# Attention and feed-forward layer over convolved audio tokens in float32

A Trainium2 kernel in raw Bass, and a series of changes to it. Each change is traced through the code, then its result is given.

The kernel drives five engine queues by hand and orders them only with semaphores. The sync queue loads pairs of batches and stores results, Pool and the vector engine run a three-tap convolution, and the tensor engine projects the result into the token space. For each batch the tensor queue then does transposes, scores, softmax transposes and value products, while the scalar queue copies PSUM banks out and applies exponentials, and the vector queue does maxima, statistics and residual adds. Most of the eight PSUM banks are shared between phases, and many SBUF operands have two copies selected by batch or pair parity. A last phase normalises again, applies two triangular-masked weight matrices with a GELU between them, and adds the residual.

## The inputs

The reference program's inputs, by name, type and shape:

~~~text
x: float32 [16, 64, 250]
L0_tok_conv_w: float32 [64, 1, 3]
L0_tok_conv_b: float32 [64]
L0_tok_lin_w: float32 [128, 64]
L0_tok_lin_b: float32 [128]
L0_tok_emb: float32 [64, 128]
L0_tok_ln_g: float32 [128]
L0_tok_ln_b: float32 [128]
L0_attn_kernel: float32 [3, 128, 128]
L0_ffn_W1: float32 [128, 128]
L0_ffn_b1: float32 [128]
L0_ffn_W2: float32 [128, 128]
L0_ffn_b2: float32 [128]
~~~

## The kernel

This version passes the check below.

~~~python
from contextlib import ExitStack
import concourse.bass as bass
from concourse import mybir
ALU = mybir.AluOpType
ACT = mybir.ActivationFunctionType
AX_X = mybir.AxisListType.X
F32 = mybir.dt.float32
BF16 = mybir.dt.bfloat16
EPS = 1e-5
SCORE_SCALE = 1.0 / 64 ** 0.5
def audio_tower(nc, x, tok_pack, emb_pack, weights, rows, out):
    NB, C, T = x.shape
    D = out.shape[2]
    H = T // 2
    NP = NB // 2
    DV = D + 1
    BIG = float(4 * T)
    x_pairs = x.rearrange("(k h) c t -> k (h c) t", h=2)
    out_pairs = out.rearrange("(j b) (a p) d -> j p (b a) d", b=2, p=H)
    with ExitStack() as ctx:
        def sb(name, shape, dt=F32):
            return ctx.enter_context(nc.sbuf_tensor(name, shape, dt))
        def sem(name):
            return ctx.enter_context(nc.semaphore(name))
        def bank(name):
            return ctx.enter_context(nc.psum_tensor(name, [128, 512], F32))
        bank_x = [bank("bank_x0"), bank("bank_x1")]
        bank_np, bank_v, bank_s0, bank_s1, bank_at, bank_o = (
            bank("bank_" + n) for n in ("np", "v", "s0", "s1", "at", "o"))
        x_ps = [t[0:H, 0:2 * D].rearrange("p (a d) -> p a d", a=2) for t in bank_x]
        n1t_ps = bank_np[:, 0:T]
        p_ps = bank_np[:, 0:T]
        v_ps = bank_v[0:H, 0:2 * D].rearrange("p (a d) -> p a d", a=2)
        s_ps = [t[0:H, 0:2 * T].rearrange("p (a t) -> p a t", a=2) for t in (bank_s0, bank_s1)]
        at_ps = bank_at[0:H, 0:2 * T].rearrange("p (c s) -> p c s", c=2)
        o_ps = bank_o[0:H, 0:2 * (D + 2)].rearrange("p (a d) -> p a d", a=2)
        sums_ps = bank_o[0:H, 260:260 + T]
        t2_ps = [t[:, 0:2 * T] for t in bank_x]
        f1_ps = [bank_s0[:, 0:2 * T], bank_v[:, 0:2 * T]]
        y_ps = [t[0:H, :].rearrange("p (n d) -> p n d", d=D) for t in (bank_np, bank_at)]
        tok_w = sb("tok_w", [128, D + 4])
        lin_t = tok_w[:, 0:D]
        conv_b = tok_w[:, D + 3:D + 4]
        lin_c = sb("lin_c", [128, D])
        lin_mean = sb("lin_mean", [128, 1])
        emb_b = sb("emb_b", [C + 1, D])
        emb_mean = sb("emb_mean", [C + 1, 1])
        emb_c = sb("emb_c", [C + 1, D])
        mean_w = sb("mean_w", [C + 1, H])
        cb = sb("cb", [C + 1, D])
        cb_rest = sb("cb_rest", [C + 1, D])
        cb_rest2 = sb("cb_rest2", [C + 1, D])
        cb_hi = sb("cb_hi", [C + 1, D], BF16)
        cb_mid = sb("cb_mid", [C + 1, D], BF16)
        cb_rows = sb("cb_rows", [C + 1, D], BF16)
        warm = sb("warm", [128, 64], BF16)
        ones_b = sb("ones_b", [C + 1, H], BF16)
        w_sb = sb("w_sb", [128, 5 * D + 1])
        wq_t, wk_t, w_v, w1_t, w2_t = (w_sb[:, n * D:(n + 1) * D] for n in range(5))
        b1_col = w_sb[:, 5 * D:5 * D + 1]
        qk_w = sb("qk_w", [128, D])
        rows_sb = sb("rows_sb", [H, 3 * D])
        gamma = rows_sb[:, 0:D]
        beta_4, b2_4 = (rows_sb[:, n * D:(n + 1) * D].unsqueeze(1).broadcast_to((H, 4, D)) for n in (1, 2))
        ones_f = sb("ones_f", [H, H])
        ident = sb("ident", [128, 128])
        neg_half = sb("neg_half", [H, 4])
        eps = sb("eps", [H, 4])
        neg_one = sb("neg_one", [H, 4])
        one = sb("one", [H, 4])
        token_row = sb("token_row", [H, T])
        token_col = sb("token_col", [H, 2])
        x_head = sb("x_head", [128, 4, T + 2])
        x_slot = sb("x_slot", [128, T + 2])
        tap0 = sb("tap0", [128, T])
        tap01 = sb("tap01", [128, T])
        xc = sb("xc", [128, T])
        squared = sb("squared", [H, 4, D])
        var_x = sb("var_x", [H, 4])
        var_x_eps = sb("var_x_eps", [H, 4])
        rstd_x = sb("rstd_x", [H, 4])
        scaled = sb("scaled", [H, 4, D])
        h_all = sb("h_all", [H, NB, 2 * D])
        h_pairs = h_all[:, :, :].rearrange("p (k b) d -> p k (b d)", b=2)
        h_tiles = h_all[:, :, :].rearrange("p (k b) (a d) -> p k (b a) d", b=2, a=2)
        hb_all = sb("hb_all", [H, NP, 4, D])
        bn1 = sb("bn1", [H, 4, 6])
        mv1 = sb("mv1", [H, 4, 2])
        var1_eps = sb("var1_eps", [H, 4])
        neg_mean1 = sb("neg_mean1", [H, 4])
        rstd1 = sb("rstd1", [H, 4])
        shift1 = sb("shift1", [H, 4])
        n1 = [sb(f"n1_{p}", [H, 2, D]) for p in range(2)]
        n1t = [sb(f"n1t{p}", [128, T]) for p in range(2)]
        pt = [sb(f"pt{p}", [128, T]) for p in range(2)]
        v_sb = [sb(f"v{p}", [H, 2, DV]) for p in range(2)]
        neg_max = [sb(f"neg_max{p}", [H, 2]) for p in range(2)]
        a_sb = [sb(f"a{p}", [H, 2, T]) for p in range(2)]
        at_sb = [sb(f"at{p}", [H, 2, T]) for p in range(2)]
        row_sum = sb("row_sum", [H, 2])
        sum_diag = sb("sum_diag", [H, T])
        least = sb("least", [H, 1])
        cand0 = sb("cand0", [H, T])
        cand = sb("cand", [H, T])
        c0 = sb("c0", [H, 1])
        keep = sb("keep", [H, 2])
        rinv = sb("rinv", [H, 2])
        rinv_keep = sb("rinv_keep", [H, 2])
        bn2 = sb("bn2", [H, 4, 6])
        mv2 = sb("mv2", [H, 4, 2])
        var2_eps = sb("var2_eps", [H, 4])
        mean2 = sb("mean2", [H, NP, 4])
        rstd2 = sb("rstd2", [H, NP, 4])
        n2 = [sb(f"n2_{p}", [H, 4, D]) for p in range(2)]
        n2t = [sb(f"n2t{p}", [128, 2 * T]) for p in range(2)]
        g_sb = [sb(f"g{p}", [128, 2 * T]) for p in range(2)]
        landed_head = [sem(f"landed_x{k}") for k in range(4)]
        landed_x, landed_tok, landed_emb, landed_w, landed_rows, out_done = (
            sem(n) for n in ("landed_x", "landed_tok", "landed_emb", "landed_w", "landed_rows", "out_done"))
        pads_zeroed, roots_consts, ident_zeroed, ident_ready, ones_ready, v_ones, iota_ready, tri_ready = (
            sem(n) for n in ("pads_zeroed", "roots_consts", "ident_zeroed", "ident_ready", "ones_ready",
                             "v_ones", "iota_ready", "tri_ready"))
        mean_w_ready, lin_centred, emb_centred, cb_mm, cb_ready, setup_step, qk_mm, qk_ready = (
            sem(n) for n in ("mean_w_ready", "lin_centred", "emb_centred", "cb_mm", "cb_ready", "setup_step",
                             "qk_mm", "qk_ready"))
        means_step, warm_ready = sem("means_step"), sem("warm_ready")
        tap0_ready, tap01_ready, conv_ready = (
            sem(n) for n in ("tap0_ready", "tap01_ready", "conv_ready"))
        xvar_ready, xvar_eps_ready, rstd_x_ready, x_scaled, h_ready = (
            sem(n) for n in ("xvar_ready", "xvar_eps_ready",
                             "rstd_x_ready", "x_scaled", "h_ready"))
        bn1_ready, stats1, eps1_ready, negm1_ready, rstd1_ready, shift1_ready, hb_ready = (
            sem(n) for n in ("bn1_ready", "stats1", "eps1_ready", "negm1_ready", "rstd1_ready",
                             "shift1_ready", "hb_ready"))
        stats2, eps2_ready, mean2_ready, rstd2_ready = (
            sem(n) for n in ("stats2", "eps2_ready", "mean2_ready", "rstd2_ready"))
        n2_ready, t2_mm, n2t_ready, f1_mm, gelu_ready, y_mm, y_ready = (
            sem(n) for n in ("n2_ready", "t2_mm", "n2t_ready", "f1_mm", "gelu_ready", "y_mm", "y_ready"))
        x_mm, n1_ready, n1t_mm, n1t_ready, p_mm, p_ready, v_mm, v_ready = (
            sem(n) for n in ("x_mm", "n1_ready", "n1t_mm", "n1t_ready", "p_mm", "p_ready", "v_mm", "v_ready"))
        s_mm, max_ready, exp_ready, at_mm, at_ready, o_mm, rinv_ready, keep_applied, resid_ready, bn2_ready = (
            sem(n) for n in ("s_mm", "max_ready", "exp_ready", "at_mm", "at_ready", "o_mm", "rinv_ready",
                             "keep_applied", "resid_ready", "bn2_ready"))
        sums_diagonal, sums_spread, sums_used = (
            sem(n) for n in ("sums_diagonal", "sums_spread", "sums_used"))
        def after(value, first):
            return not isinstance(value, int) or value >= first
        WARM = (12, 3, 3, 3)
        block = ctx.enter_context(nc.Block())
        @block.sync
        def _(sp):
            sp.dma_start(x_head[:, 0, 1:T + 1], x_pairs[0]).then_inc(landed_head[0], 16)
            sp.dma_start(x_head[:, 1, 1:T + 1], x_pairs[1]).then_inc(landed_head[1], 16)
            sp.dma_start(w_sb[:, :], weights).then_inc(landed_w, 16)
            sp.dma_start(x_head[:, 2, 1:T + 1], x_pairs[2]).then_inc(landed_head[2], 16)
            sp.dma_start(x_head[:, 3, 1:T + 1], x_pairs[3]).then_inc(landed_head[3], 16)
            sp.dma_start(x_slot[:, 1:T + 1], x_pairs[4]).then_inc(landed_x, 16)
            with sp.Fori(5, NP) as k:
                sp.wait_ge(conv_ready, k)
                sp.dma_start(x_slot[:, 1:T + 1], x_pairs[k]).then_inc(landed_x, 16)
            with sp.Fori(0, NP) as j:
                sp.wait_ge(y_ready, j + 1)
                sp.dma_start(out_pairs[j], hb_all[:, j, :, :]).then_inc(out_done, 16)
            sp.wait_ge(out_done, 16 * NP)
        @block.gpsimd
        def _(pool):
            def first_tap(src):
                pool.tensor_scalar(tap0[:, :], src[:, 0:T], tok_w[:, D:D + 1], conv_b,
                                   ALU.mult, ALU.add).then_inc(tap0_ready, 1)
            def root_x(pair, par=0, m=2):
                tiles, done = slice(2 * par, 2 * par + 2 * m), 2 * pair + par + m
                pool.wait_ge(xvar_ready, 2 * done)
                pool.tensor_tensor(var_x_eps[:, tiles], var_x[:, tiles], eps[:, tiles], ALU.add)\
                    .then_inc(xvar_eps_ready, m)
                pool.wait_ge(xvar_eps_ready, done)
                pool.tensor_tensor(rstd_x[:, tiles], var_x_eps[:, tiles], neg_half[:, tiles], ALU.pow)\
                    .then_inc(rstd_x_ready, m)
            def root_1(pair, par=0, m=2):
                tiles, done = slice(2 * par, 2 * par + 2 * m), 2 * pair + par + m
                pool.wait_ge(stats1, done)
                pool.tensor_tensor(var1_eps[:, tiles], mv1[:, tiles, 1], eps[:, tiles], ALU.add).then_inc(eps1_ready, m)
                pool.tensor_tensor(neg_mean1[:, tiles], mv1[:, tiles, 0], neg_one[:, tiles], ALU.mult)\
                    .then_inc(negm1_ready, m)
                pool.wait_ge(eps1_ready, done)
                if after(done, 3):
                    pool.wait_ge(n1_ready, done - 2)
                pool.tensor_tensor(rstd1[:, tiles], var1_eps[:, tiles], neg_half[:, tiles], ALU.pow)\
                    .then_inc(rstd1_ready, m)
                pool.wait_ge(negm1_ready, done)
                pool.wait_ge(rstd1_ready, done)
                pool.tensor_tensor(shift1[:, tiles], neg_mean1[:, tiles], rstd1[:, tiles], ALU.mult)\
                    .then_inc(shift1_ready, m)
            def root_2(k):
                pool.wait_ge(stats2, k + 1)
                pool.tensor_tensor(var2_eps[:, :], mv2[:, :, 1], eps[:, :], ALU.add).then_inc(eps2_ready, 1)
                pool.tensor_tensor(mean2[:, k, :], mv2[:, :, 0], one[:, :], ALU.mult).then_inc(mean2_ready, 1)
                pool.wait_ge(eps2_ready, k + 1)
                pool.tensor_tensor(rstd2[:, k, :], var2_eps[:, :], neg_half[:, :], ALU.pow).then_inc(rstd2_ready, 1)
            def add_beta(k):
                pool.wait_ge(x_scaled, 2 * k + 2)
                pool.tensor_tensor(h_tiles[:, k, :, :], scaled[:, :, :], beta_4, ALU.add).then_inc(h_ready, 2)
            def add_b2(k):
                pool.wait_ge(resid_ready, 2 * k + 2)
                pool.tensor_tensor(hb_all[:, k, :, :], h_tiles[:, k, :, :], b2_4, ALU.add).then_inc(hb_ready, 1)
            pool.memset(x_head[:, :, 0:1], 0.0).then_inc(pads_zeroed, 1)
            pool.memset(x_head[:, :, T + 1:T + 2], 0.0).then_inc(pads_zeroed, 1)
            pool.memset(x_slot[:, 0:1], 0.0).then_inc(pads_zeroed, 1)
            pool.memset(x_slot[:, T + 1:T + 2], 0.0).then_inc(pads_zeroed, 1)
            pool.memset(neg_half[:, :], -0.5).then_inc(roots_consts, 1)
            pool.memset(eps[:, :], EPS).then_inc(roots_consts, 1)
            pool.memset(neg_one[:, :], -1.0).then_inc(roots_consts, 1)
            pool.memset(one[:, :], 1.0).then_inc(roots_consts, 1)
            pool.memset(ident[:, :], 0.0).then_inc(ident_zeroed, 1)
            for p in range(2):
                pool.memset(v_sb[p][:, :, D:DV], 1.0).then_inc(v_ones, 1)
            pool.wait_ge(ident_zeroed, 1)
            pool.affine_select(out=ident[:, :], in_=ident[:, :], compare_op=ALU.not_equal, fill=1.0,
                               base=0, pattern=[[-1, 128]], channel_multiplier=1).then_inc(ident_ready, 1)
            pool.wait_ge(pads_zeroed, 4)
            pool.wait_ge(landed_tok, 16)
            pool.wait_ge(landed_head[0], 16)
            first_tap(x_head[:, 0, :])
            pool.iota(token_row[:, :], pattern=[[1, T]], base=0, channel_multiplier=0,
                      allow_small_or_imprecise_dtypes=True).then_inc(iota_ready, 1)
            pool.iota(token_col[:, :], pattern=[[H, 2]], base=0, channel_multiplier=1,
                      allow_small_or_imprecise_dtypes=True).then_inc(iota_ready, 1)
            pool.wait_ge(tap01_ready, 1)
            pool.wait_ge(landed_head[1], 16)
            first_tap(x_head[:, 1, :])
            pool.wait_ge(roots_consts, 4)
            root_x(0, 0, 1)
            root_x(0, 1, 1)
            root_1(0, 0, 1)
            root_x(1, 0, 1)
            root_1(0, 1, 1)
            pool.wait_ge(tap01_ready, 2)
            pool.wait_ge(landed_head[2], 16)
            first_tap(x_head[:, 2, :])
            root_x(1, 1, 1)
            root_1(1, 0, 1)
            pool.wait_ge(landed_head[3], 16)
            pool.wait_ge(tap01_ready, 3)
            first_tap(x_head[:, 3, :])
            root_1(1, 1, 1)
            pool.wait_ge(landed_w, 16)
            for w in (w1_t, w2_t):
                pool.affine_select(out=w, in_=w, compare_op=ALU.is_ge, fill=0.0, base=0,
                                   pattern=[[1, D]], channel_multiplier=-1).then_inc(tri_ready, 1)
            root_x(2)
            pool.wait_ge(landed_rows, 16)
            add_beta(2)
            pool.wait_ge(landed_x, 16)
            pool.wait_ge(tap01_ready, 4)
            first_tap(x_slot)
            with pool.Fori(1, NP - 4) as k:
                root_1(k + 1)
                root_x(k + 2)
                pool.wait_ge(landed_x, 16 * k + 16)
                pool.wait_ge(tap01_ready, k + 4)
                add_beta(k + 2)
                first_tap(x_slot)
                root_2(k - 1)
            for k in range(NP - 4, NP - 2):
                root_1(k + 1)
                root_x(k + 2)
                add_beta(k + 2)
                root_2(k - 1)
            root_1(NP - 1)
            root_2(NP - 3)
            add_b2(0)
            add_b2(1)
            root_2(NP - 2)
            add_b2(2)
            root_2(NP - 1)
            with pool.Fori(3, NP) as k:
                add_b2(k)
        @block.tensor
        def _(pe):
            def turn_n1(b, par):
                pe.wait_ge(n1_ready, b + 1)
                if after(b, 1):
                    pe.wait_ge(p_ready, b)
                for a in range(2):
                    last = nc.tensor.transpose(n1t_ps[:, a * H:(a + 1) * H], n1[par][:, a, :], ident[0:H, 0:H])
                last.then_inc(n1t_mm, 1)
            def queries(b, par):
                pe.wait_ge(n1t_ready, b + 1)
                nc.tensor.matmul(p_ps, qk_w[:, :], n1t[par][:, :], start=True, stop=True).then_inc(p_mm, 1)
            def values(b, par):
                if after(b, 1):
                    pe.wait_ge(v_ready, b)
                for a in range(2):
                    last = nc.tensor.matmul(v_ps[:, a, :], n1t[par][:, a * H:(a + 1) * H], w_v,
                                            start=True, stop=True)
                last.then_inc(v_mm, 1)
            def scores(b, par):
                pe.wait_ge(p_ready, b + 1)
                for a in range(2):
                    last = nc.tensor.matmul(s_ps[par][:, a, :], pt[par][:, a * H:(a + 1) * H], n1t[par][:, :],
                                            start=True, stop=True)
                last.then_inc(s_mm, 1)
            def turn_a(b, par):
                pe.wait_ge(exp_ready, b + 1)
                if after(b, 1):
                    pe.wait_ge(at_ready, b)
                for a in range(2):
                    for c in range(2):
                        last = nc.tensor.transpose(at_ps[:, c, a * H:(a + 1) * H],
                                                   a_sb[par][:, a, c * H:(c + 1) * H], ident[0:H, 0:H])
                last.then_inc(at_mm, 1)
            def attend(b, par):
                pe.wait_ge(at_ready, b + 1)
                pe.wait_ge(v_ready, b + 1)
                if after(b, 1):
                    pe.wait_ge(resid_ready, b)
                for a in range(2):
                    for c in range(2):
                        last = nc.tensor.matmul(o_ps[:, a, 0:DV], at_sb[par][:, c, a * H:(a + 1) * H],
                                                v_sb[par][:, c, :], start=(c == 0), stop=(c == 1))
                last.then_inc(o_mm, 1)
            def project(pair, pars=(0, 1)):
                pe.wait_ge(conv_ready, pair + 1)
                pe.wait_ge(x_scaled, 2 * pair + pars[-1] - 1)
                for a in range(2):
                    for par in pars:
                        half = slice(par * C, (par + 1) * C)
                        nc.tensor.matmul(x_ps[par][:, a, :], xc[half, a * H:(a + 1) * H], lin_c[half, :],
                                         start=True, stop=False)
                    for par in pars:
                        last = nc.tensor.matmul(x_ps[par][:, a, :], ones_b[:, 0:H], cb_rows[:, :],
                                                start=False, stop=True)
                        if a == 1:
                            last.then_inc(x_mm, 1)
            def keep_warm(count):
                for _ in range(count):
                    nc.tensor.matmul(bank_o[0:64, :], warm[:, :], warm[:, :].unsqueeze(1).broadcast_to((128, 8, 64)),
                                     start=True, stop=True)
            pe.wait_ge(warm_ready, 1)
            keep_warm(WARM[0])
            pe.wait_ge(ones_ready, 2)
            pe.wait_ge(mean_w_ready, 2)
            pe.wait_ge(emb_centred, 1)
            nc.tensor.matmul(bank_s0[0:H, 0:D], mean_w[:, :], emb_c[:, :], start=True, stop=True)\
                .then_inc(cb_mm, 1)
            emb_twice = emb_c[:, :].unsqueeze(1).broadcast_to((C + 1, 2, D))
            for par in range(2):
                nc.tensor.matmul(x_ps[par], mean_w[:, :], emb_twice, start=True, stop=False)
            pe.wait_ge(lin_centred, 1)
            pe.wait_ge(conv_ready, 1)
            for par in range(2):
                half = slice(par * C, (par + 1) * C)
                for a in range(2):
                    last = nc.tensor.matmul(x_ps[par][:, a, :], xc[half, a * H:(a + 1) * H], lin_c[half, :],
                                            start=False, stop=(a == 1))
                last.then_inc(x_mm, 1)
            pe.wait_ge(landed_w, 16)
            nc.tensor.matmul(bank_v[:, 0:D], wq_t, wk_t, start=True, stop=True).then_inc(qk_mm, 1)
            pe.wait_ge(cb_ready, 3)
            keep_warm(WARM[1])
            project(1, (0,))
            keep_warm(WARM[2])
            project(1, (1,))
            keep_warm(WARM[3])
            pe.wait_ge(ident_ready, 1)
            turn_n1(0, 0)
            pe.wait_ge(qk_ready, 1)
            queries(0, 0)
            values(0, 0)
            scores(0, 0)
            turn_n1(1, 1)
            queries(1, 1)
            values(1, 1)
            turn_a(0, 0)
            scores(1, 1)
            project(2)
            turn_n1(2, 0)
            pe.wait_ge(sums_diagonal, 1)
            nc.tensor.matmul(sums_ps, ones_f[:, :], sum_diag[:, :], start=True, stop=True).then_inc(sums_spread, 1)
            pe.wait_ge(sums_used, 1)
            pe.wait_ge(v_ones, 2)
            attend(0, 0)
            with pe.Fori(1, NP - 2) as k:
                project(k + 2)
                queries(2 * k, 0)
                values(2 * k, 0)
                turn_a(2 * k - 1, 1)
                scores(2 * k, 0)
                turn_n1(2 * k + 1, 1)
                attend(2 * k - 1, 1)
                queries(2 * k + 1, 1)
                values(2 * k + 1, 1)
                turn_a(2 * k, 0)
                scores(2 * k + 1, 1)
                turn_n1(2 * k + 2, 0)
                attend(2 * k, 0)
            for b in range(NB - 4, NB - 1):
                queries(b, b % 2)
                values(b, b % 2)
                turn_a(b - 1, 1 - b % 2)
                scores(b, b % 2)
                turn_n1(b + 1, 1 - b % 2)
                attend(b - 1, 1 - b % 2)
            def turn_n2(j, par):
                pe.wait_ge(n2_ready, j + 1)
                if after(j, 2):
                    pe.wait_ge(n2t_ready, j - 1)
                for n in range(4):
                    last = nc.tensor.transpose(t2_ps[par][:, n * H:(n + 1) * H], n2[par][:, n, :], ident[0:H, 0:H])
                last.then_inc(t2_mm, 1)
            def up(j, par):
                pe.wait_ge(n2t_ready, j + 1)
                if after(j, 2):
                    pe.wait_ge(gelu_ready, j - 1)
                nc.tensor.matmul(f1_ps[par], w1_t, n2t[par][:, :], start=True, stop=True).then_inc(f1_mm, 1)
            def down(j, par):
                pe.wait_ge(gelu_ready, j + 1)
                for n in range(4):
                    last = nc.tensor.matmul(y_ps[par][:, n, :], g_sb[par][:, n * H:(n + 1) * H], w2_t,
                                            start=True, stop=True)
                last.then_inc(y_mm, 1)
            queries(NB - 1, 1)
            values(NB - 1, 1)
            turn_a(NB - 2, 0)
            scores(NB - 1, 1)
            turn_n2(0, 0)
            attend(NB - 2, 0)
            pe.wait_ge(tri_ready, 2)
            turn_n2(1, 1)
            up(0, 0)
            turn_a(NB - 1, 1)
            attend(NB - 1, 1)
            up(1, 1)
            turn_n2(2, 0)
            down(0, 0)
            with pe.Fori(1, NP // 2 - 1) as m:
                turn_n2(2 * m + 1, 1)
                up(2 * m, 0)
                down(2 * m - 1, 1)
                turn_n2(2 * m + 2, 0)
                up(2 * m + 1, 1)
                down(2 * m, 0)
            turn_n2(NP - 1, 1)
            up(NP - 2, 0)
            down(NP - 3, 1)
            up(NP - 1, 1)
            pe.wait_ge(y_ready, NP - 3)
            down(NP - 2, 0)
            pe.wait_ge(y_ready, NP - 2)
            down(NP - 1, 1)
        @block.scalar
        def _(act):
            act.dma_start(tok_w[:, :], tok_pack).then_inc(landed_tok, 16)
            act.dma_start(emb_b[:, :], emb_pack).then_inc(landed_emb, 16)
            act.dma_start(rows_sb[:, :], rows.broadcast_to((H, 3 * D))).then_inc(landed_rows, 16)
            def squares(n):
                nc.scalar.activation(squared[:, n, :], x_ps[n // 2][:, n % 2, :], ACT.Square, scale=float(D) ** -0.5,
                                     accum_out=var_x[:, n:n + 1]).then_inc(xvar_ready, 1)
            def normalize_1(pair, par):
                act.wait_ge(shift1_ready, 2 * pair + 1 + par)
                if after(pair, 1):
                    act.wait_ge(n1t_mm, 2 * pair + par - 1)
                for a in range(2):
                    n = 2 * par + a
                    last = nc.scalar.activation(n1[par][:, a, :], h_pairs[:, pair, n * D:(n + 1) * D], ACT.Identity,
                                                bias=shift1[:, n:n + 1], scale=rstd1[:, n:n + 1])
                last.then_inc(n1_ready, 1)
            def out_n1t(b, par):
                act.wait_ge(n1t_mm, b + 1)
                if after(b, 2):
                    act.wait_ge(s_mm, b - 1)
                nc.scalar.activation(n1t[par][:, :], n1t_ps, ACT.Copy).then_inc(n1t_ready, 1)
            def out_p(b, par):
                act.wait_ge(p_mm, b + 1)
                nc.scalar.activation(pt[par][:, :], p_ps, ACT.Copy).then_inc(p_ready, 1)
            def out_v(b, par):
                act.wait_ge(v_mm, b + 1)
                if after(b, 2):
                    act.wait_ge(o_mm, b - 1)
                nc.scalar.activation(v_sb[par][:, :, 0:D], v_ps, ACT.Copy).then_inc(v_ready, 1)
            def exps(b, par):
                act.wait_ge(max_ready, b + 1)
                for a in range(2):
                    last = nc.scalar.activation(a_sb[par][:, a, :], s_ps[par][:, a, :], ACT.Exp,
                                                bias=neg_max[par][:, a:a + 1])
                last.then_inc(exp_ready, 1)
            def out_at(b, par):
                act.wait_ge(at_mm, b + 1)
                nc.scalar.activation(at_sb[par][:, :, :], at_ps, ACT.Copy).then_inc(at_ready, 1)
            def step(k, norm=True, xs=True):
                normalize_1(k, 1)
                if xs:
                    act.wait_ge(x_mm, 2 * k + 6)
                    squares(0)
                    squares(1)
                out_p(2 * k, 0)
                if xs:
                    squares(2)
                    squares(3)
                out_v(2 * k, 0)
                out_at(2 * k - 1, 1)
                out_n1t(2 * k + 1, 1)
                exps(2 * k, 0)
                out_p(2 * k + 1, 1)
                if norm:
                    normalize_1(k + 1, 0)
                out_v(2 * k + 1, 1)
                out_at(2 * k, 0)
                if norm:
                    out_n1t(2 * k + 2, 0)
                exps(2 * k + 1, 1)
            def head_squares(b, par):
                act.wait_ge(x_mm, b + 1)
                squares(2 * par)
                squares(2 * par + 1)
            head_squares(0, 0)
            head_squares(1, 1)
            act.wait_ge(qk_mm, 1)
            nc.scalar.activation(qk_w[:, :], bank_v[:, 0:D], ACT.Copy, scale=SCORE_SCALE).then_inc(qk_ready, 1)
            head_squares(2, 0)
            normalize_1(0, 0)
            out_n1t(0, 0)
            head_squares(3, 1)
            out_p(0, 0)
            out_v(0, 0)
            normalize_1(0, 1)
            out_n1t(1, 1)
            exps(0, 0)
            out_p(1, 1)
            out_v(1, 1)
            out_at(0, 0)
            normalize_1(1, 0)
            act.wait_ge(x_mm, 6)
            for n in range(4):
                squares(n)
            out_n1t(2, 0)
            exps(1, 1)
            with act.Fori(1, NP - 2) as k:
                step(k)
            step(NP - 2, xs=False)
            step(NP - 1, norm=False, xs=False)
            def out_n2t(j, par):
                act.wait_ge(t2_mm, j + 1)
                if after(j, 2):
                    act.wait_ge(f1_mm, j - 1)
                nc.scalar.activation(n2t[par][:, :], t2_ps[par], ACT.Copy).then_inc(n2t_ready, 1)
            def gelu(j, par):
                act.wait_ge(f1_mm, j + 1)
                nc.scalar.activation(g_sb[par][:, :], f1_ps[par], ACT.Gelu, bias=b1_col).then_inc(gelu_ready, 1)
            out_n2t(0, 0)
            out_n2t(1, 1)
            out_at(NB - 1, 1)
            gelu(0, 0)
            with act.Fori(1, NP // 2) as m:
                for par in (1, 0):
                    out_n2t(2 * m + 1 - par, 1 - par)
                    gelu(2 * m - par, par)
            gelu(NP - 1, 1)
        @block.vector
        def _(dve):
            steps = [0]
            def chain(ins):
                steps[0] += 1
                ins.then_inc(setup_step, 1)
                dve.wait_ge(setup_step, steps[0])
            def second_tap(k, src):
                if isinstance(k, int) and k >= 1:
                    dve.wait_ge(conv_ready, k)
                dve.wait_ge(tap0_ready, k + 1)
                nc.vector.scalar_tensor_tensor(tap01[:, :], src[:, 1:T + 1], tok_w[:, D + 1:D + 2], tap0[:, :],
                                               ALU.mult, ALU.add).then_inc(tap01_ready, 1)
            def third_tap(k, src):
                dve.wait_ge(tap01_ready, k + 1)
                if after(k, 1):
                    dve.wait_ge(x_mm, 2 * k)
                nc.vector.scalar_tensor_tensor(xc[:, :], src[:, 2:T + 2], tok_w[:, D + 2:D + 3], tap01[:, :],
                                               ALU.mult, ALU.add).then_inc(conv_ready, 1)
            def scale_x(pair, par=0, m=2):
                done = 2 * pair + par + m
                dve.wait_ge(rstd_x_ready, done)
                if after(done, 3):
                    dve.wait_ge(h_ready, done - 2)
                for n in range(2 * par, 2 * par + 2 * m):
                    last = nc.vector.scalar_tensor_tensor(scaled[:, n, :], x_ps[n // 2][:, n % 2, :], rstd_x[:, n:n + 1],
                                                          gamma, ALU.mult, ALU.mult)
                last.then_inc(x_scaled, m)
            def stats_1(pair, par=0, m=2):
                dve.wait_ge(h_ready, 2 * pair + par + m)
                for n in range(2 * par, 2 * par + 2 * m):
                    last = nc.vector.bn_stats(bn1[:, n, :], h_pairs[:, pair, n * D:(n + 1) * D])
                last.then_inc(bn1_ready, m)
            def aggregate_1(par=0, m=2):
                for n in range(2 * par, 2 * par + 2 * m):
                    last = nc.vector.bn_aggr(mv1[:, n, :], bn1[:, n, :])
                last.then_inc(stats1, m)
            def head(pair, par):
                b = 2 * pair + par
                scale_x(pair, par, 1)
                dve.wait_ge(x_scaled, b + 1)
                nc.vector.tensor_tensor(h_tiles[:, pair, 2 * par:2 * par + 2, :], scaled[:, 2 * par:2 * par + 2, :],
                                        beta_4[:, 0:2, :], ALU.add).then_inc(h_ready, 1)
                stats_1(pair, par, 1)
                dve.wait_ge(bn1_ready, b + 1)
                if b >= 2:
                    dve.wait_ge(shift1_ready, b - 1)
                aggregate_1(par, 1)
            def row_max(b, par):
                dve.wait_ge(s_mm, b + 1)
                nc.vector.tensor_reduce(neg_max[par][:, :], s_ps[par], AX_X, ALU.max, negate=True).then_inc(max_ready, 1)
            def residual(b):
                dve.wait_ge(o_mm, b + 1)
                nc.vector.reciprocal(rinv[:, :], o_ps[:, :, D]).then_inc(rinv_ready, 1)
                dve.wait_ge(rinv_ready, b + 1)
                nc.vector.tensor_tensor(rinv_keep[:, :], rinv[:, :], keep[:, :], ALU.mult).then_inc(keep_applied, 1)
                dve.wait_ge(keep_applied, b + 1)
                for a in range(2):
                    h = h_all[:, b, a * D:(a + 1) * D]
                    last = nc.vector.scalar_tensor_tensor(h, o_ps[:, a, 0:D], rinv_keep[:, a:a + 1], h,
                                                          ALU.mult, ALU.add)
                last.then_inc(resid_ready, 1)
            def stats_2(k, par):
                dve.wait_ge(resid_ready, 2 * k + 1 + par)
                for n in (2 * par, 2 * par + 1):
                    last = nc.vector.bn_stats(bn2[:, n, :], h_pairs[:, k, n * D:(n + 1) * D])
                last.then_inc(bn2_ready, 1)
            def aggregate_2():
                for n in range(4):
                    last = nc.vector.bn_aggr(mv2[:, n, :], bn2[:, n, :])
                last.then_inc(stats2, 1)
            nc.vector.memset(warm[:, :], 1.0).then_inc(warm_ready, 1)
            nc.vector.memset(mean_w[0:C, :], 1.0 / C).then_inc(mean_w_ready, 1)
            nc.vector.memset(mean_w[C:C + 1, :], 1.0).then_inc(mean_w_ready, 1)
            nc.vector.memset(ones_b[:, :], 1.0).then_inc(ones_ready, 1)
            nc.vector.memset(ones_f[:, :], 1.0).then_inc(ones_ready, 1)
            chain(nc.vector.memset(cb_rows[:, :], 0.0))
            dve.wait_ge(landed_tok, 16)
            nc.vector.tensor_reduce(lin_mean[:, :], lin_t, AX_X, ALU.add).then_inc(means_step, 1)
            dve.wait_ge(landed_emb, 16)
            nc.vector.tensor_reduce(emb_mean[:, :], emb_b[:, :], AX_X, ALU.add).then_inc(means_step, 1)
            dve.wait_ge(means_step, 2)
            nc.vector.tensor_scalar(lin_mean[:, :], lin_mean[:, :], 1.0 / D, None, ALU.mult).then_inc(means_step, 1)
            nc.vector.tensor_scalar(emb_mean[:, :], emb_mean[:, :], 1.0 / D, None, ALU.mult).then_inc(means_step, 1)
            dve.wait_ge(means_step, 4)
            nc.vector.tensor_scalar(emb_c[:, :], emb_b[:, :], emb_mean[:, :], None, ALU.subtract)\
                .then_inc(emb_centred, 1)
            second_tap(0, x_head[:, 0, :])
            nc.vector.tensor_scalar(lin_c[:, :], lin_t, lin_mean[:, :], None, ALU.subtract).then_inc(lin_centred, 1)
            third_tap(0, x_head[:, 0, :])
            dve.wait_ge(cb_mm, 1)
            cb_ps = bank_s0[0:C + 1, 0:D]
            chain(nc.vector.tensor_copy(cb_hi[:, :], cb_ps))
            chain(nc.vector.tensor_tensor(cb_rest[:, :], cb_ps, cb_hi[:, :], ALU.subtract))
            chain(nc.vector.tensor_copy(cb_mid[:, :], cb_rest[:, :]))
            chain(nc.vector.tensor_tensor(cb_rest2[:, :], cb_rest[:, :], cb_mid[:, :], ALU.subtract))
            nc.vector.tensor_copy(cb_rows[0:1, :], cb_hi[0:1, :]).then_inc(cb_ready, 1)
            nc.vector.tensor_copy(cb_rows[32:33, :], cb_mid[32:33, :]).then_inc(cb_ready, 1)
            nc.vector.tensor_copy(cb_rows[64:65, :], cb_rest2[64:65, :]).then_inc(cb_ready, 1)
            second_tap(1, x_head[:, 1, :])
            third_tap(1, x_head[:, 1, :])
            dve.wait_ge(landed_rows, 16)
            head(0, 0)
            head(0, 1)
            head(1, 0)
            second_tap(2, x_head[:, 2, :])
            row_max(0, 0)
            head(1, 1)
            third_tap(2, x_head[:, 2, :])
            second_tap(3, x_head[:, 3, :])
            row_max(1, 1)
            third_tap(3, x_head[:, 3, :])
            dve.wait_ge(exp_ready, 1)
            chain(nc.vector.tensor_reduce(row_sum[:, :], s_ps[0], AX_X, ALU.add))
            for a in range(2):
                last = nc.vector.tensor_scalar(sum_diag[:, a * H:(a + 1) * H], ident[0:H, 0:H], row_sum[:, a:a + 1],
                                               None, ALU.mult)
            last.then_inc(sums_diagonal, 1)
            scale_x(2)
            dve.wait_ge(sums_spread, 1)
            chain(nc.vector.tensor_reduce(least[:, :], sums_ps, AX_X, ALU.min))
            nc.vector.tensor_scalar(cand0[:, :], sums_ps, least[:, :], BIG, ALU.is_gt, ALU.mult).then_inc(sums_used, 1)
            dve.wait_ge(iota_ready, 2)
            dve.wait_ge(sums_used, 1)
            chain(nc.vector.tensor_tensor(cand[:, :], cand0[:, :], token_row[:, :], ALU.add))
            chain(nc.vector.tensor_reduce(c0[:, :], cand[:, :], AX_X, ALU.min))
            chain(nc.vector.tensor_scalar(keep[:, :], token_col[:, :], c0[:, :], None, ALU.not_equal))
            with dve.Fori(1, NP - 3) as k:
                residual(2 * k - 2)
                stats_1(k + 1)
                dve.wait_ge(bn1_ready, 2 * k + 4)
                dve.wait_ge(shift1_ready, 2 * k + 2)
                second_tap(k + 3, x_slot)
                aggregate_1()
                third_tap(k + 3, x_slot)
                row_max(2 * k, 0)
                stats_2(k - 1, 0)
                residual(2 * k - 1)
                stats_2(k - 1, 1)
                scale_x(k + 2)
                dve.wait_ge(bn2_ready, 2 * k)
                row_max(2 * k + 1, 1)
                aggregate_2()
            def finish(j, par):
                dve.wait_ge(y_mm, j + 1)
                dve.wait_ge(hb_ready, j + 1)
                nc.vector.tensor_tensor(hb_all[:, j, :, :], y_ps[par], hb_all[:, j, :, :],
                                        ALU.add).then_inc(y_ready, 1)
            def normalize_2(j, par):
                dve.wait_ge(mean2_ready, j + 1)
                dve.wait_ge(rstd2_ready, j + 1)
                if after(j, 2):
                    dve.wait_ge(t2_mm, j - 1)
                for n in range(4):
                    last = nc.vector.tensor_scalar(n2[par][:, n, :], h_pairs[:, j, n * D:(n + 1) * D],
                                                   mean2[:, j, n:n + 1], rstd2[:, j, n:n + 1],
                                                   ALU.subtract, ALU.mult)
                last.then_inc(n2_ready, 1)
            for k in range(NP - 3, NP):
                residual(2 * k - 2)
                if k < NP - 1:
                    stats_1(k + 1)
                    dve.wait_ge(bn1_ready, 2 * k + 4)
                    dve.wait_ge(shift1_ready, 2 * k + 2)
                    aggregate_1()
                else:
                    normalize_2(1, 1)
                row_max(2 * k, 0)
                stats_2(k - 1, 0)
                residual(2 * k - 1)
                if k < NP - 2:
                    scale_x(k + 2)
                elif k < NP - 1:
                    normalize_2(0, 0)
                row_max(2 * k + 1, 1)
                stats_2(k - 1, 1)
                dve.wait_ge(bn2_ready, 2 * k)
                dve.wait_ge(rstd2_ready, k - 1)
                aggregate_2()
            residual(NB - 2)
            stats_2(NP - 1, 0)
            normalize_2(2, 0)
            residual(NB - 1)
            stats_2(NP - 1, 1)
            dve.wait_ge(bn2_ready, NB)
            dve.wait_ge(rstd2_ready, NP - 1)
            aggregate_2()
            normalize_2(3, 1)
            finish(0, 0)
            with dve.Fori(1, NP // 2 - 1) as m:
                for par in (1, 0):
                    normalize_2(2 * m + 3 - par, 1 - par)
                    finish(2 * m - par, par)
            for j in range(NP - 3, NP):
                finish(j, j % 2)
def kernel(x, L0_tok_conv_w, L0_tok_conv_b, L0_tok_lin_w, L0_tok_lin_b, L0_tok_emb, L0_tok_ln_g, L0_tok_ln_b,
           L0_attn_kernel, L0_ffn_W1, L0_ffn_b1, L0_ffn_W2, L0_ffn_b2):
    import numpy as np
    import concourse.bacc as bacc
    from concourse.bass_utils import run_bass_kernel_spmd
    tok = np.concatenate([L0_tok_lin_w.T, L0_tok_conv_w[:, 0, :], L0_tok_conv_b[:, None]], axis=1)
    arrays = {
        "x_dram": np.ascontiguousarray(x),
        "tok_dram": np.ascontiguousarray(np.concatenate([tok, tok], axis=0)),
        "emb_dram": np.ascontiguousarray(np.concatenate([L0_tok_emb, L0_tok_lin_b[None, :]], axis=0)),
        "weights_dram": np.ascontiguousarray(np.concatenate(
            [L0_attn_kernel[0].T, L0_attn_kernel[1].T, L0_attn_kernel[2], L0_ffn_W1.T, L0_ffn_W2.T,
             L0_ffn_b1[:, None]], axis=1)),
        "rows_dram": np.ascontiguousarray(np.concatenate([L0_tok_ln_g, L0_tok_ln_b, L0_ffn_b2])[None, :]),
    }
    nc = bacc.Bacc("TRN2", target_bir_lowering=False, num_devices=1)
    args = [nc.dram_tensor(n, a.shape, mybir.dt.from_np(a.dtype), kind="ExternalInput").ap()
            for n, a in arrays.items()]
    out_shape = (x.shape[0], x.shape[2], L0_tok_lin_w.shape[0])
    args.append(nc.dram_tensor("out_dram", out_shape, F32, kind="ExternalOutput").ap())
    audio_tower(nc, *args)
    r = run_bass_kernel_spmd(nc, [arrays], core_ids=[0])
    return r.results[0]["out_dram"]
~~~

## The check

Each version is built for the chip and then run in the instruction-level simulator with its race detector on. The run must end, and the outputs must be finite and agree with the reference within bounds. A version can fail by a data race (a PSUM bank conflict among them), a semaphore race, a deadlock, NaN or inf, wrong values, a read of memory that it has not written, or a refusal by the build. The simulator fills memory that was never written with NaN and refuses most reads of bytes that still belong to an earlier tile.

## Change 1, to the kernel above

~~~diff
--- before.py
+++ after.py
@@ -53,8 +53,7 @@
         cb_hi = sb("cb_hi", [C + 1, D], BF16)
         cb_mid = sb("cb_mid", [C + 1, D], BF16)
         cb_rows = sb("cb_rows", [C + 1, D], BF16)
-        warm = sb("warm", [128, 64], BF16)
-        ones_b = sb("ones_b", [C + 1, H], BF16)
+        ones_b = sb("ones_b", [C + 1, 512], BF16)
         w_sb = sb("w_sb", [128, 5 * D + 1])
         wq_t, wk_t, w_v, w1_t, w2_t = (w_sb[:, n * D:(n + 1) * D] for n in range(5))
         b1_col = w_sb[:, 5 * D:5 * D + 1]
@@ -123,7 +122,7 @@
         mean_w_ready, lin_centred, emb_centred, cb_mm, cb_ready, setup_step, qk_mm, qk_ready = (
             sem(n) for n in ("mean_w_ready", "lin_centred", "emb_centred", "cb_mm", "cb_ready", "setup_step",
                              "qk_mm", "qk_ready"))
-        means_step, warm_ready = sem("means_step"), sem("warm_ready")
+        means_step = sem("means_step")
         tap0_ready, tap01_ready, conv_ready = (
             sem(n) for n in ("tap0_ready", "tap01_ready", "conv_ready"))
         xvar_ready, xvar_eps_ready, rstd_x_ready, x_scaled, h_ready = (
@@ -145,7 +144,7 @@
             sem(n) for n in ("sums_diagonal", "sums_spread", "sums_used"))
         def after(value, first):
             return not isinstance(value, int) or value >= first
-        WARM = (12, 3, 3, 3)
+        WARM = (10, 2, 2, 3)
         block = ctx.enter_context(nc.Block())
         @block.sync
         def _(sp):
@@ -242,16 +241,16 @@
             pool.wait_ge(tap01_ready, 3)
             first_tap(x_head[:, 3, :])
             root_1(1, 1, 1)
-            pool.wait_ge(landed_w, 16)
-            for w in (w1_t, w2_t):
-                pool.affine_select(out=w, in_=w, compare_op=ALU.is_ge, fill=0.0, base=0,
-                                   pattern=[[1, D]], channel_multiplier=-1).then_inc(tri_ready, 1)
             root_x(2)
             pool.wait_ge(landed_rows, 16)
             add_beta(2)
             pool.wait_ge(landed_x, 16)
             pool.wait_ge(tap01_ready, 4)
             first_tap(x_slot)
+            pool.wait_ge(landed_w, 16)
+            for w in (w1_t, w2_t):
+                pool.affine_select(out=w, in_=w, compare_op=ALU.is_ge, fill=0.0, base=0,
+                                   pattern=[[1, D]], channel_multiplier=-1).then_inc(tri_ready, 1)
             with pool.Fori(1, NP - 4) as k:
                 root_1(k + 1)
                 root_x(k + 2)
@@ -278,8 +277,6 @@
         def _(pe):
             def turn_n1(b, par):
                 pe.wait_ge(n1_ready, b + 1)
-                if after(b, 1):
-                    pe.wait_ge(p_ready, b)
                 for a in range(2):
                     last = nc.tensor.transpose(n1t_ps[:, a * H:(a + 1) * H], n1[par][:, a, :], ident[0:H, 0:H])
                 last.then_inc(n1t_mm, 1)
@@ -333,11 +330,9 @@
                             last.then_inc(x_mm, 1)
             def keep_warm(count):
                 for _ in range(count):
-                    nc.tensor.matmul(bank_o[0:64, :], warm[:, :], warm[:, :].unsqueeze(1).broadcast_to((128, 8, 64)),
-                                     start=True, stop=True)
-            pe.wait_ge(warm_ready, 1)
+                    nc.tensor.matmul(bank_o[0:H, :], ones_b[:, 0:H], ones_b[:, :], start=True, stop=True)
+            pe.wait_ge(ones_ready, 2)
             keep_warm(WARM[0])
-            pe.wait_ge(ones_ready, 2)
             pe.wait_ge(mean_w_ready, 2)
             pe.wait_ge(emb_centred, 1)
             nc.tensor.matmul(bank_s0[0:H, 0:D], mean_w[:, :], emb_c[:, :], start=True, stop=True)\
@@ -626,7 +621,6 @@
                 for n in range(4):
                     last = nc.vector.bn_aggr(mv2[:, n, :], bn2[:, n, :])
                 last.then_inc(stats2, 1)
-            nc.vector.memset(warm[:, :], 1.0).then_inc(warm_ready, 1)
             nc.vector.memset(mean_w[0:C, :], 1.0 / C).then_inc(mean_w_ready, 1)
             nc.vector.memset(mean_w[C:C + 1, :], 1.0).then_inc(mean_w_ready, 1)
             nc.vector.memset(ones_b[:, :], 1.0).then_inc(ones_ready, 1)
~~~

The change warms the tensor engine from a widened `ones_b` instead of `warm`, moves the masking of `w1_t` and `w2_t` later, and drops the `p_ready` wait in `turn_n1`. Two things are to be checked: whether `ones_b` is fully written before `keep_warm` reads it, and whether `out_p` has read `bank_np` before the next `turn_n1` overwrites it.

`ones_b` is now C + 1 rows of 512 bf16 values, and `nc.vector.memset(ones_b[:, :], 1.0)` writes all of it. `ones_ready` gets one increment from that memset and one from the memset of `ones_f`. `pe.wait_ge(ones_ready, 2)` needs both, and it now stands ahead of `keep_warm(WARM[0])`. Those memsets wait for nothing. The warm-up output is 512 float32 columns of `bank_o`, one bank, and all four warm-up calls precede the matmuls whose `bank_o` results are read. The operand is complete before its first read.

`turn_n1(b)` overwrites `bank_np`, from which `out_p(b - 1)` reads and raises `p_ready` to b. On the tensor queue every `turn_n1(b)` with b of 1 or more follows `scores(b - 1)`, whose first line waits for `p_ready` of b. The dropped wait asked for the same count.

The later masking still follows `pool.wait_ge(landed_w, 16)` and gives `tri_ready` 2. The only wait on `tri_ready` stands after the tensor queue's attention loops and before `up(0, 0)`, and nothing ahead of the masks depends on it.

Verdict: it passes the check.

Result: the version passed the check.

## Change 2, to the kernel above

~~~diff
--- before.py
+++ after.py
@@ -310,7 +310,6 @@
                 last.then_inc(at_mm, 1)
             def attend(b, par):
                 pe.wait_ge(at_ready, b + 1)
-                pe.wait_ge(v_ready, b + 1)
                 if after(b, 1):
                     pe.wait_ge(resid_ready, b)
                 for a in range(2):
@@ -370,19 +369,18 @@
             turn_n1(1, 1)
             queries(1, 1)
             values(1, 1)
+            project(2)
             turn_a(0, 0)
             scores(1, 1)
-            project(2)
             turn_n1(2, 0)
+            pe.wait_ge(v_ones, 2)
+            attend(0, 0)
             pe.wait_ge(sums_diagonal, 1)
             nc.tensor.matmul(sums_ps, ones_f[:, :], sum_diag[:, :], start=True, stop=True).then_inc(sums_spread, 1)
-            pe.wait_ge(sums_used, 1)
-            pe.wait_ge(v_ones, 2)
-            attend(0, 0)
             with pe.Fori(1, NP - 2) as k:
-                project(k + 2)
                 queries(2 * k, 0)
                 values(2 * k, 0)
+                project(k + 2)
                 turn_a(2 * k - 1, 1)
                 scores(2 * k, 0)
                 turn_n1(2 * k + 1, 1)
@@ -414,6 +412,8 @@
                 nc.tensor.matmul(f1_ps[par], w1_t, n2t[par][:, :], start=True, stop=True).then_inc(f1_mm, 1)
             def down(j, par):
                 pe.wait_ge(gelu_ready, j + 1)
+                if after(j, 2):
+                    pe.wait_ge(y_ready, j - 1)
                 for n in range(4):
                     last = nc.tensor.matmul(y_ps[par][:, n, :], g_sb[par][:, n * H:(n + 1) * H], w2_t,
                                             start=True, stop=True)
~~~

The change drops the `v_ready` and `sums_used` waits, runs `attend(0, 0)` before the sums matmul, moves `project`, and adds a `y_ready` wait to `down`. Two things are to be checked: whether `out_v` has filled `v_sb` before `attend` reads it, and whether `bank_o` writes for `o_ps` and `sums_ps` stay ordered against the vector queue's reads.

`attend(b)` reads `v_sb[par]`, which `out_v(b)` fills, and still waits for `at_ready` of b + 1. On the scalar queue `out_v(0)` and `out_v(2 * k)` precede the `out_at` of the same batch, and `out_v(2 * k + 1)` comes before its `out_at`, which stands in the next `step` or after the last one. The Trainium skill's page "PSUM — Partial Sum Buffer" states that the ScalarE queue is strict FIFO and that a starting matmul clears written bits, not data. So `at_ready` covers `out_v`.

`y_ps` holds four blocks of D in 512 columns, so D is 128 and `o_ps` ends at column 260, where `sums_ps` begins. The sums matmul therefore leaves the closed sums of `attend(0, 0)` intact. The vector queue reads `sums_ps` after `sums_spread` reaches 1 and only then runs `residual(0)`. The next `bank_o` write, `attend(1, 1)`, waits for `resid_ready` of 1.

The moved `project(k + 2)` needs `conv_ready` of k + 3 and `x_scaled` of 2k + 4, both raised before vector iteration k, and `queries(2 * k)` and `values(2 * k)`, now ahead of it, need only scalar copies made before `step(k)`. The moved `project(2)` needs the third tap of pair 2 and `head(1, 1)`, which stand ahead of `row_max(1, 1)` on the vector queue. `down(j)` wants `finish(j - 2)`, which needs from the tensor queue only instructions that stand ahead of `down(j)`.

Verdict: it passes the check.

Result: the version passed the check.

## Change 3, on top of change 1

~~~diff
--- before.py
+++ after.py
@@ -241,16 +241,16 @@
             pool.wait_ge(tap01_ready, 3)
             first_tap(x_head[:, 3, :])
             root_1(1, 1, 1)
+            pool.wait_ge(landed_w, 16)
+            for w in (w1_t, w2_t):
+                pool.affine_select(out=w, in_=w, compare_op=ALU.is_ge, fill=0.0, base=0,
+                                   pattern=[[1, D]], channel_multiplier=-1).then_inc(tri_ready, 1)
             root_x(2)
             pool.wait_ge(landed_rows, 16)
             add_beta(2)
             pool.wait_ge(landed_x, 16)
             pool.wait_ge(tap01_ready, 4)
             first_tap(x_slot)
-            pool.wait_ge(landed_w, 16)
-            for w in (w1_t, w2_t):
-                pool.affine_select(out=w, in_=w, compare_op=ALU.is_ge, fill=0.0, base=0,
-                                   pattern=[[1, D]], channel_multiplier=-1).then_inc(tri_ready, 1)
             with pool.Fori(1, NP - 4) as k:
                 root_1(k + 1)
                 root_x(k + 2)
@@ -277,6 +277,8 @@
         def _(pe):
             def turn_n1(b, par):
                 pe.wait_ge(n1_ready, b + 1)
+                if after(b, 1):
+                    pe.wait_ge(p_ready, b)
                 for a in range(2):
                     last = nc.tensor.transpose(n1t_ps[:, a * H:(a + 1) * H], n1[par][:, a, :], ident[0:H, 0:H])
                 last.then_inc(n1t_mm, 1)
~~~

The change moves the masking of `w1_t` and `w2_t` back ahead of `root_x(2)` and restores the `p_ready` wait in `turn_n1`. Two things are to be checked: whether `p_ready` can reach each awaited count without the `turn_n1` that waits for it, and whether `landed_w` and `tri_ready` keep the masking after the load and before `up`.

`turn_n1(b)` now waits for `p_ready` of b, which `out_p(b - 1)` raises. That copy waits for `p_mm` of b, from `queries(b - 1)`, which is earlier on the tensor queue. On the scalar queue `out_p(0)` precedes `out_n1t(1)`, `out_p(1)` precedes `out_n1t(2)`, and `step` keeps `out_p(2 * k)` ahead of `out_n1t(2 * k + 1)` and `out_p(2 * k + 1)` ahead of `out_n1t(2 * k + 2)`. So `out_p(b - 1)` never sits behind a copy that needs `turn_n1(b)`. `scores(b - 1)`, ahead of `turn_n1(b)`, already waits for the same count, so the restored wait is met on arrival.

The masks rewrite `w1_t` and `w2_t` after `pool.wait_ge(landed_w, 16)`. The weight load is issued by the sync queue before any of its waits, so Pool passes. Columns 0 to 3D of `w_sb`, which the earlier matmuls read, are not touched. Each `affine_select` adds 1 to `tri_ready`, and `pe.wait_ge(tri_ready, 2)` stands before `up(0, 0)`, the first reader of `w1_t`. `down(0, 0)`, the first reader of `w2_t`, follows later.

Verdict: it passes the check.

Result: the version passed the check.
